# A change to a kernel

A Trainium2 kernel in raw Bass. Each change is traced through the code before it is run; then its result is given, and at the end why.

## The inputs

From the reference program:

~~~python
kernel_name = 'mk_conv_attn_hybrid_d4_conv_nchw128_r4_6cc230'
~~~

The reference program's inputs, by name, type and shape:

~~~text
x: float32 [32, 32, 16, 16]
L0_conv_g: float32 [32]
L0_conv_w_qkv: float32 [384, 32]
L0_conv_mem_kv: float32 [2, 4, 32, 4]
L0_conv_w_out: float32 [32, 128]
L0_conv_b_out: float32 [32]
L1_conv_weight_comp: float32 [32, 169]
L1_conv_kpe: float32 [1, 1, 51, 51]
L2_attn_v_matrix: float32 [4, 8, 1, 32, 32]
L2_attn_q_matrix: float32 [4, 8, 1, 32, 32]
L2_ffn_router_w: float32 [32, 8]
L2_ffn_router_b: float32 [8]
L2_ffn_expert_w: float32 [8, 32, 32]
L2_ffn_expert_b: float32 [8, 32]
L3_attn_Wq: float32 [32, 32]
L3_attn_bq: float32 [32]
L3_attn_Wk: float32 [32, 32]
L3_attn_bk: float32 [32]
L3_attn_Wv: float32 [32, 32]
L3_attn_bv: float32 [32]
L3_attn_Wu: float32 [32, 64]
L3_attn_bu: float32 [64]
L3_attn_pos_w: float32 [1023]
L3_attn_ln_gamma: float32 [64]
L3_attn_ln_beta: float32 [64]
L3_attn_Wf: float32 [64, 32]
L3_attn_bf: float32 [32]
L3_ffn_ffn_w1: float32 [33, 19, 32, 128]
L3_ffn_ffn_b1: float32 [33, 19, 128]
L3_ffn_ffn_w2: float32 [33, 19, 128, 32]
L3_ffn_ffn_b2: float32 [33, 19, 32]
L3_ffn_wq: float32 [33, 19, 32, 32]
L3_ffn_wk: float32 [33, 19, 32, 32]
L3_ffn_wv: float32 [33, 19, 32, 32]
L3_ffn_wo: float32 [33, 19, 32, 32]
L3_ffn_attn_mask: bool [33, 19]
L3_ffn_ffn_mask: bool [33, 19]
~~~

## The kernel

This version passes the check below. Parts that the changes do not touch are left out, as marked.

~~~python
import concourse.bass as bass
import numpy as np
from concourse import mybir
from contextlib import ExitStack
F32 = mybir.dt.float32
BF16 = mybir.dt.bfloat16
I32 = mybir.dt.int32
ALU = mybir.AluOpType
ACT = mybir.ActivationFunctionType
AXX = mybir.AxisListType.X
B, C, H, W = 32, 32, 16, 16
N = H * W
J, G = 4, 8
S = N // 128
COLS = G * N
CH = 512
NCH = COLS // CH
QN = 4
NQ = N // QN
HEADS, DH = 4, 32
MEM = 4
KS, CONV_P = 51, 13
R = H - 1
CLASSES = 9
CLASS0 = 2
CLASS_SPANS = [(-15, -8), (-7, -4), (-3, -2), (-1, -1), (0, 0), (1, 1), (2, 3), (4, 7), (8, 15)]
LAYERS, ZHEADS = 4, 8
# ... lines 28 to 34 stand in the diff
class Mem:
    pass
def gather_squares(pe, m, bank, sq, g, first, final):
    for q in range(QN):
        mm = pe.matmul(m.ps[32 * q:32 * q + 32, bank, 0:NQ], m.gather[:, g, :],
                       sq[:, g * N + q * NQ:g * N + (q + 1) * NQ], start=first, stop=final)
    return mm
SPREAD_SETS = ((0, 0, G // 2), (4, G // 2, G))
BANKS_FREE = NCH // 2
def spread_rows(pe, m, spread):
    for bank, g0, g1 in SPREAD_SETS:
# ... lines 46 to 51 left out
def spread_chunk(m, k):
    bank, g0, g1 = SPREAD_SETS[k // BANKS_FREE]
    at = (2 * k - g0) * NQ
# ... lines 55 to 60 left out
def token_norm(m, sem, name, parts, outs, eps, mean_w, gamma=None, ready=None):
# ... lines 62 to 71 left out
    ps = m.ps
# ... lines 73 to 104 left out
    def run_act(act):
# ... lines 106 to 110 left out
        act.activation(m.rstd[:, NQ:2 * NQ], ps[:, NCH, 0:NQ], ACT.Sqrt, bias=eps,
                       scale=1.0 / (C * n)).then_inc(std_ready, 1)
# ... lines 113 to 123 left out
def instance_norm(nc, m, sem, name, src, dst, src_loaded, beside_sp, first_act=None, beside_pool=None, then_act=None,
# ... lines 125 to 130 left out
    with nc.Block() as block:
        @block.vector
        def _(dve):
            for g in range(G):
                if src_loaded and g % 2 == 0:
                    dve.wait_ge(src_loaded[g // 2], 16)
                dve.bn_stats(m.bst[:, 6 * g:6 * g + 6], src[:, g * N:(g + 1) * N]).then_inc(stats, 1)
# ... lines 138 to 141 left out
            dve.reciprocal(m.inv8[:, :], m.std8[:, :]).then_inc(inv, 1)
            dve.wait_ge(inv, 1)
            for g in range(G):
                c = slice(g * N, (g + 1) * N)
                dve.tensor_scalar(dst[:, c], src[:, c], m.bag[:, 2 * g:2 * g + 1], m.inv8[:, g:g + 1],
                                  ALU.subtract, ALU.mult).then_inc(done, 1)
        @block.scalar
        def _(act):
# ... lines 150 to 152 left out
            act.activation(m.std8[:, :], m.bag[:, 1:2 * G:2], ACT.Sqrt, bias=m.eps[:, 0:1]).then_inc(std, 1)
# ... lines 154 to 162 left out
        if beside_pe:
            @block.tensor
            def _(pe):
# ... lines 166 to 191 stand in the diff
    qsum_ready = sem("la_qsum_ready")
    qinv_ready = sem("la_qinv_ready")
# ... lines 194 to 232 stand in the diff
                    mm = gather_squares(pe, m, 4, m.tmpB, g, g == 0, g == G - 1)
            mm.then_inc(norm2_ready, 1)
            pe.wait_ge(inv_ready, 2)
# ... lines 236 to 324 stand in the diff
            dve.reciprocal(m.rstd[:, 0:NQ], m.rstd[:, NQ:2 * NQ]).then_inc(inv_ready, 1)
            for k in range(NCH):
                c = slice(k * CH, (k + 1) * CH)
# ... lines 328 to 384 stand in the diff
                dve.wait_ge(out_ready, k + 1)
                dve.scalar_tensor_tensor(m.x[:, c], ps[:, k, :], m.bout[:, 0:1], m.x[:, c],
                                         ALU.add, ALU.add).then_inc(added, 1)
        @block.scalar
        def _(act):
            for k in range(NCH):
                c = slice(k * CH, (k + 1) * CH)
# ... lines 392 to 432 stand in the diff
            sp.dma_start(m.scratch_w, m.wclass[:, :, :]).then_inc(m.classes_stored, 16)
            sp.wait_ge(m.classes_stored, 16)
            sp.wait_ge(qt_copied, UN)
            for half, dst in enumerate((m.bl, m.br)):
                for q in range(8):
                    src = bass.AP(tensor=m.scratch_w.tensor, offset=m.scratch_w.offset + (q + half) * (2 * R + 1),
                                  ap=[[1, W], [CLASSES * (2 * R + 1), C], [1, W]])
# ... lines 440 to 463 stand in the diff
    zt = m.tmpA
    T = m.big
# ... lines 466 to 470 left out
    turned = sem("cv_turned")
    turned_copied = sem("cv_turned_copied")
# ... lines 473 to 480 left out
    with nc.Block() as block:
        @block.sync
        def _(sp):
            sp.wait_ge(turned_copied, 1)
            last = d.pos_w.shape[0] - 1
# ... lines 486 to 498 left out
        def _(pe):
# ... lines 500 to 504 left out
            pe.matmul(ps[:, 4, :], m.exchange[:, :], m.kmat_rev[:, :, :].rearrange("p s n -> p (s n)"),
                      start=True, stop=True).then_inc(turned, 1)
# ... lines 507 to 519 left out
            pe.matmul(ps[:, 5, :], m.exchange[:, :], m.relt[:, :, :].rearrange("p s n -> p (s n)"),
                      start=True, stop=True).then_inc(turned, 1)
# ... lines 522 to 565 left out
def linear_transformer(nc, m, sem):
    ps = m.ps
# ... lines 568 to 591 left out
    def half(t, hf):
# ... lines 593 to 721 left out
    ps = m.ps
# ... lines 723 to 797 left out
            def step(ins):
                nonlocal n
                ins.then_inc(steps, 1)
                n += 1
                dve.wait_ge(steps, n)
# ... lines 803 to 859 left out
    ps = m.ps
# ... lines 861 to 868 left out
    v_ready = sem("sa_v_ready")
# ... lines 870 to 880 left out
    order = [(g, h, jp) for g in range(G) for h in range(AH) for jp in range(2)]
# ... lines 882 to 884 left out
    LAG = 6
    def rows_of(j):
        return slice(32 * j, 32 * j + 32)
# ... lines 888 to 1100 left out
def routed_blocks(nc, m, sem):
    ps = m.ps
# ... lines 1103 to 1120 left out
    def rows_of(j):
        return slice(32 * j, 32 * j + 32)
# ... lines 1123 to 1132 left out
    def in_turns(eng, regs, body, turns=2):
# ... lines 1134 to 1145 left out
    with nc.Block() as block:
# ... lines 1147 to 1170 left out
        def _(pe):
            regs = registers(pe, "pe")
            def body(p):
# ... lines 1174 to 1233 left out
                def project(k, bank):
                    pe.wait_ge(old["z2_copied"], k + 1)
                    pe.matmul(ps[:, bank, :], m.sabd[:, :], h[:, k * CH:(k + 1) * CH],
                              start=True, stop=True).then_inc(sg["u_ready"], 1)
# ... lines 1238 to 1287 left out
                def feed_forward():
                    pe.wait_ge(sg["up_loaded"], 16)
                    def up(w):
                        k, j = divmod(w, J)
                        rows = slice(32 * j, 32 * j + 32)
# ... lines 1293 to 1337 left out
        def _(act):
            regs = registers(act, "act")
            def body(p):
                sg = sets[p]
                def attention():
# ... lines 1343 to 1345 left out
                    def copy_values(k, bank):
                        act.wait_ge(sg["vt_ready"], k + 1)
                        act.activation(vtok[:, k * CH:(k + 1) * CH], ps[:, bank, :], ACT.Copy).then_inc(sg["vt_copied"], 1)
# ... lines 1349 to 1364 left out
                def down(k):
                    act.wait_ge(sg["z2_ready"], k + 1)
                    act.activation(h[:, k * CH:(k + 1) * CH], ps[:, 7 - k % 2, :], ACT.Identity,
                                   bias=m.b2[:, p:p + 1]).then_inc(sg["z2_copied"], 1)
# ... lines 1369 to 1395 left out
        def _(pool):
# ... lines 1397 to 1399 left out
            def body(p):
                sg, old = sets[p], sets[1 - p]
                def split(g):
                    mx = m.mx[:, g, :].rearrange("p (j s) -> p s j", s=S)
                    part = [m.parts[:, g % 2, :, :, 3 * g + i] for i in range(3)]
# ... lines 1405 to 1407 left out
                    pool.tensor_copy(part[0], mx).then_inc(sg["parts"], 1)
                    pool.wait_ge(sg["parts"], 4 * g + 1)
                    pool.tensor_tensor(m.left[:, :, :], mx, part[0], ALU.subtract).then_inc(sg["parts"], 1)
                    pool.wait_ge(sg["parts"], 4 * g + 2)
                    pool.tensor_copy(part[1], m.left[:, :, :]).then_inc(sg["parts"], 1)
                    pool.wait_ge(sg["parts"], 4 * g + 3)
                    pool.tensor_tensor(part[2], m.left[:, :, :], part[1], ALU.subtract).then_inc(sg["parts"], 1)
                def normalise(g):
                    pool.wait_ge(sg["inv_done"], g + 1)
                    pool.tensor_tensor(h[:, g * N:(g + 1) * N], m.yz[:, g, 0:N], m.yz[:, g, N:2 * N],
                                       ALU.mult).then_inc(sg["y_done"], 1)
# ... lines 1419 to 1437 left out
        def _(dve):
            regs = registers(dve, "dve")
            def choose(p, again=True):
                n = 0
                def step(ins):
                    nonlocal n
                    ins.then_inc(ctl, 1)
                    n += 1
                    dve.wait_ge(ctl, n)
# ... lines 1447 to 1456 left out
                st = m.state[:, 4 * p:4 * p + 3]
# ... lines 1458 to 1534 left out
    with nc.Block() as block:
        @block.vector
        def _(dve):
            for k in range(NCH):
                c = slice(k * CH, (k + 1) * CH)
                dve.tensor_tensor(m.x[:, c], m.x[:, c], h[:, c], ALU.add).then_inc(added, 1)
# ... lines 1541 to 1548 left out
def place(nc, m, ctx):
    def sb(name, shape, dt=F32):
        return ctx.enter_context(nc.sbuf_tensor(name, shape, dt))
    m.ps = ctx.enter_context(nc.psum_tensor("ps", [128, 8, CH], F32))
    R_ = sb("R", [128, 4 * B * N])
    P_ = sb("P", [128, 2 * COLS])
    Q_ = sb("Q", [128, 2 * COLS])
    m.x = sb("x", [128, COLS])
    m.z = sb("z", [128, COLS])
    m.tmpA = sb("tmpA", [128, COLS])
    m.tmpB, m.rstd = Q_[:, 0:COLS], Q_[:, COLS:2 * COLS]
    def view(at, names, dims, dt=F32, base=R_):
        size = 1
        for d in dims:
            size *= d
        t = base[:, at:at + (size // 2 if dt == BF16 else size)]
        if dt != F32:
            t = t.bitcast(dt)
        if len(dims) == 1:
            return t
        letters = "abcde"[:len(dims)]
        kw = {letters[i]: dims[i] for i in range(1, len(dims))}
# ... lines 1571 to 1579 stand in the diff
    m.qv = view(at, "", [LAYERS * ZHEADS * (128 + 32)])
    m.qbd = view(at, "", [LAYERS, ZHEADS, 128]); at += LAYERS * ZHEADS * 128
# ... lines 1582 to 1588 left out
    at = 3 * r + COLS + 1024
# ... lines 1590 to 1592 left out
    at = 0
# ... lines 1594 to 1611 left out
    m.atab = view(3 * r, "", [512])
    m.sel = view(3 * r, "", [G, 128], BF16)
    m.parts = view(3 * r + 1792, "", [2, S, J, 32], BF16)
    m.mrow = view(3 * r + 2048, "", [2, N], BF16)
    m.mx = view(3 * r + 2304, "", [G, J * S])
    m.left = view(3 * r + 2368, "", [S, J])
    m.z1 = view(2 * r - 8 * CH, "", [8, CH])
    def packed(t, dims_of):
        out, at = [], 0
        for dims in dims_of:
            out.append(view(at, "", dims, base=t))
            at += int(np.prod(dims))
# ... lines 1624 to 1631 stand in the diff
     m.bet, m.bu, m.bf, m.bqk, m.wqkbd, m.wvbd, m.rwbd, m.wubd, m.wfbd, revop, revstep, m.hcol) = packed(
        m.lasting, [[128], [128], [128], [AH, 32], [32], [E], [J], [E], [C], [C], [2], [2], [2], [1], [2],
# ... lines 1634 to 1637 left out
    m.identb = sb("identb", [128, 128], BF16)
    m.blkmean = sb("blkmean", [128, 128])
    m.blkmean64 = sb("blkmean64", [128, 128])
# ... lines 1641 to 1643 left out
    m.gs = sb("gs", [128, 1])
    m.small = sb("small", [128, 4])
    m.warm = sb("warm", [1, 1])
    m.bst = sb("bst", [128, 6 * G])
    m.bag = sb("bag", [128, 2 * G])
# ... lines 1649 to 1659 stand in the diff
    m.bl = view(3 * r, "", [C, W])
    m.br = view(3 * r + CH, "", [C, W])
    m.bparts = (view(0, "", [3, CH], BF16, base=P_), view(3 * r + 3200, "", [3, CH], BF16))
    m.onehot = (view(3 * r + 3200 + 768, "", [23 * W], BF16), view(3 * r + 3200 + 768 + 192, "", [23 * W], BF16))
# ... lines 1664 to 1668 left out
    at = COLS + 12 * N + 6 * CH + 2 * N
# ... lines 1670 to 1675 left out
    m.b1 = sb("b1", [128, 2])
    m.b2 = sb("b2", [128, 2])
    m.state = sb("state", [1, 8], I32)
    m.packed = sb("packed", [1, 1], I32)
# ... lines 1680 to 1687 left out
    m.base = view(2 * r + 5120, "", [NB + 1, NOPS])[0:1]
# ... lines 1689 to 1693 left out
def load_first(nc, m, sem, d):
    x_loaded = [sem(f"ld_x_loaded_{k}") for k in range(NCH)]
    set_up = sem("ld_set_up")
    def start_sp(sp):
        src = d.x.rearrange("(g j) c n -> (j c) g n", j=J)
        for k in range(NCH):
            sp.dma_start(m.x[:, k * CH:(k + 1) * CH].rearrange("p (g n) -> p g n", g=2),
                         src[:, 2 * k:2 * k + 2, :]).then_inc(x_loaded[k], 16)
        for s in range(S):
            for y in range(H // S):
                first = KS // 2 - R
                src = toeplitz_rows(d.kpe, (first + y + (S - 1 - s) * (H // S)) * KS + first, 1,
# ... lines 1706 to 1717 stand in the diff
        pool.memset(m.eps[:, 1:2], EPS_A).then_inc(set_up, 1)
        pool.memset(m.ones32[:, :], 1.0).then_inc(set_up, 1)
        pool.memset(m.lim[:, :], float(SPAN)).then_inc(set_up, 1)
    instance_norm(nc, m, sem, "gn0", m.x, m.z, x_loaded, start_sp, start_act, set_values)
def load_second(nc, m, sem, d):
    def start(sp):
        sp.dma_start(m.qv[:, :], d.qv).then_inc(m.loaded, 16)
        sp.dma_start(m.ew4[:, :, :], d.ew4).then_inc(m.loaded, 16)
        sp.dma_start(m.sele32[:, :, :], d.sele).then_inc(m.loaded, 16)
        sp.dma_start(m.masks[:, :, :], d.masks).then_inc(m.loaded, 16)
        sp.wait_ge(m.loaded_kpe, 16 * S * (H // S))
    cast = sem("l2_cast")
    left = sem("l2_left")
    rest = [t[:, :, :].rearrange("p c x -> p (c x)") for t in (m.bl, m.br)]
    def first_parts(act):
        for s, t in enumerate((m.ol, m.orr)):
            act.activation(m.onehot[s][:, :], t[:, :], ACT.Copy).then_inc(cast, 1)
        act.wait_ge(m.loaded_classes, 16 * 16)
        for s in range(2):
            act.activation(m.bparts[s][:, 0, :], rest[s], ACT.Copy).then_inc(cast, 1)
    def second_parts(act):
        for s in range(2):
            act.wait_ge(left, s + 1)
            act.activation(m.bparts[s][:, 1, :], rest[s], ACT.Copy).then_inc(cast, 1)
    def leave(pool):
        pool.wait_ge(m.loaded_classes, 16 * 16)
        for s in range(2):
            pool.wait_ge(cast, s + 3)
            pool.tensor_tensor(rest[s], rest[s], m.bparts[s][:, 0, :], ALU.subtract).then_inc(left, 1)
        for s in range(2):
            pool.wait_ge(cast, s + 5)
            pool.tensor_tensor(m.bparts[s][:, 2, :], rest[s], m.bparts[s][:, 1, :], ALU.subtract).then_inc(left, 1)
    instance_norm(nc, m, sem, "gn1", m.x, m.z, None, start, first_parts, leave, second_parts,
                  lambda pe: keep_busy(pe, m, 7, 8))
def prepare(dve, m, made):
    n = 0
    def step(ins):
        nonlocal n
# ... lines 1756 to 1763 stand in the diff
        step(dve.tensor_copy(m.ebpart[:, i, :], m.ebrep[:, :]))
        step(dve.tensor_tensor(m.ebrep[:, :], m.ebrep[:, :], m.ebpart[:, i, :], ALU.subtract))
        step(dve.tensor_tensor(m.ebbd[:, i, :].rearrange("p (j c) -> p j c", j=J),
                               m.ebpart[:, i, None, :].broadcast_to([128, J, C]),
# ... lines 1768 to 1778 left out
    base = m.base[:, :, :]
# ... lines 1780 to 1785 left out
def conv_attn_hybrid(nc, d):
    m = Mem()
    with ExitStack() as ctx:
        def stages(*runs, last=False):
            sems = []
            with ExitStack() as own:
                def sem(name):
                    sems.append(own.enter_context(nc.semaphore(name)))
                    return sems[-1]
# ... lines 1795 to 1815 left out
        m.scratch_w = nc.dram_tensor("scratch_w", [C, CLASSES, 2 * R + 1], F32, kind="Internal").ap()
# ... lines 1817 to 1820 left out
        m.loaded = ctx.enter_context(nc.semaphore("loaded"))
        m.loaded_classes = ctx.enter_context(nc.semaphore("loaded_classes"))
        m.classes_stored = ctx.enter_context(nc.semaphore("classes_stored"))
# ... lines 1824 to 1828 left out
def constants():
    import numpy as np
    p = np.arange(128)
    f = np.float32
# ... lines 1833 to 1839 stand in the diff
           "hcol": (p[:, None] % 32 // AHD == np.arange(AH)[None, :]).astype(f),
           "revop": (64 - np.arange(NOPS))[None, :].astype(f),
           "revstep": (64 - np.arange(NB + 1))[None, :].astype(f)}
    part, j, e = p // 32, p // E % J, p % E
# ... lines 1844 to 1849 left out
    own = (p[:, None] // C == b[None, :] % J)[:, None, :] & (b[None, None, :] // J == np.arange(G)[None, :, None])
# ... lines 1851 to 1858 left out
    for name, first, lo in (("ol", 0, -R), ("orr", 1, -R + 8)):
# ... lines 1860 to 1866 left out
def kernel(**inputs):
# ... lines 1868 to 1872 left out
    def tile(t):
        return np.tile(t, (J, 1))
# ... lines 1875 to 1879 left out
    def rows(t, n=128):
        return np.repeat(t.reshape(1, -1), n, axis=0)
    def below(t):
        return np.concatenate([t, np.zeros((128 - t.shape[0], t.shape[1]), t.dtype)])
    c = constants()
    eb, ew = a["L2_ffn_expert_b"], a["L2_ffn_expert_w"]
# ... lines 1886 to 1892 stand in the diff
               c["jmask"], rows(a["L2_ffn_router_b"]), np.tile(eb, (128 // E, 1)), rows(a["L3_attn_bv"]),
               tile(a["L3_attn_ln_gamma"].reshape(2, C).T), tile(a["L3_attn_ln_beta"].reshape(2, C).T),
               tile(a["L3_attn_bu"].reshape(2, C).T), tile(a["L3_attn_bf"].reshape(C, 1)),
# ... lines 1896 to 1929 left out
~~~

## The check

Each version is built for the chip and then run in the instruction-level simulator with its race detector on. The run must end, and the outputs must be finite and agree with the reference within bounds. A version can fail by a data race, a semaphore race, a deadlock, NaN or inf, wrong values, a read of memory that it has not written, or a refusal by the build. The simulator fills memory that was never written with NaN and refuses most reads of bytes that still belong to an earlier tile.

## Change 1, to the kernel above

~~~diff
--- before.py
+++ after.py
@@ -28,7 +28,7 @@
 E = 8
 AH, AHD = 4, 8
 NB, NOPS, HID = 33, 19, 128
-EARLY = 128 + 2 * 23 * W + 384 + C + MEM + 128 + B + 2 + CONV_P ** 2
+EARLY = 128 + 2 * 23 * W + 384 + C + MEM + 128 + MEM + 2 + CONV_P ** 2
 LASTING = 3 * 128 + AH * 32 + 32 + E + J + E + 2 * C + 9 + 7 * 128 + J * E + NOPS + NB + 1 + AH
 TOP, SPAN = 64, 8192
 EPS_GN, EPS_T, EPS_A = 1e-5, 1e-5, 1e-3
@@ -166,26 +166,40 @@
                 beside_pe(pe)
 def linear_attention(nc, m, sem):
     ps = m.ps
-    UN = G // 2 * J
-    LAG = 8
-    ek, ekt, vt, qt, qf = m.r0, m.r1, m.r2, m.r3, m.r0
-    xn = m.tmpA
+    UN = G * S
+    RND = 4
+    xn, ek, qt, qf = m.tmpA, m.ek, m.qtok, m.r0
     squared = sem("la_squared")
     norm2_ready = sem("la_norm2_ready")
     norm_ready = sem("la_norm_ready")
     inv_ready = sem("la_inv_ready")
     spread = sem("la_spread")
     w_scaled = sem("la_w_scaled")
+    wo_spread = sem("la_wo_spread")
+    wvo_ready = sem("la_wvo_ready")
+    wvo_made = sem("la_wvo_made")
     xn_ready = sem("la_xn_ready")
-    proj_ready = sem("la_proj_ready")
-    wvq_made = sem("la_wvq_made")
     classes = sem("la_classes")
+    ones_set = sem("la_ones_set")
+    memmax_ready = sem("la_memmax_ready")
+    memexp_done = sem("la_memexp_done")
+    mem_ready = sem("la_mem_ready")
+    mem_copied = sem("la_mem_copied")
+    w2mem_ready = sem("la_w2mem_ready")
+    w2mem_copied = sem("la_w2mem_copied")
+    kproj_ready = sem("la_kproj_ready")
     kmax_ready = sem("la_kmax_ready")
-    knegmax_ready = sem("la_knegmax_ready")
+    km_ready = sem("la_km_ready")
+    parts = sem("la_parts")
+    turned = sem("la_turned")
+    turned_copied = sem("la_turned_copied")
+    f_done = sem("la_f_done")
+    memterm = sem("la_memterm")
+    v_ready = sem("la_v_ready")
+    v_copied = sem("la_v_copied")
+    k_ready = sem("la_k_ready")
     kexp_done = sem("la_kexp_done")
-    kt_ready = sem("la_kt_ready")
-    kt_copied = sem("la_kt_copied")
-    v_copied = sem("la_v_copied")
+    q_ready = sem("la_q_ready")
     qmax_ready = sem("la_qmax_ready")
     qsub_done = sem("la_qsub_done")
     qexp_done = sem("la_qexp_done")
@@ -194,39 +208,32 @@
     qnorm_done = sem("la_qnorm_done")
     qt_ready = sem("la_qt_ready")
     qt_copied = sem("la_qt_copied")
-    memmax_ready = sem("la_memmax_ready")
-    memshift_done = sem("la_memshift_done")
-    memexp_done = sem("la_memexp_done")
-    memsum = sem("la_memsum")
-    memt_ready = sem("la_memt_ready")
-    memt_copied = sem("la_memt_copied")
-    memv_masked = sem("la_memv_masked")
-    ctx_ready = sem("la_ctx_ready")
-    ctx_copied = sem("la_ctx_copied")
     w2_ready = sem("la_w2_ready")
+    w2_summed = sem("la_w2_summed")
+    kinv_ready = sem("la_kinv_ready")
     w2_scaled = sem("la_w2_scaled")
     out_ready = sem("la_out_ready")
     added = sem("la_added")
-    order = [("k", u) for u in range(UN)] + [(p, u) for u in range(UN) for p in ("q", "v")]
-    def bank_free(eng, w):
-        if w >= 4:
-            p, u = order[w - 4]
-            if p == "k":
-                eng.wait_ge(kexp_done, 2 * (u + 1))
-            elif p == "v":
-                eng.wait_ge(v_copied, u + 1)
-            else:
-                eng.wait_ge(qsub_done, u + 1)
-    def unit(u):
-        return u % 4, 2 * (u // 4)
-    def tile(t, u):
-        g, s = divmod(u, S)
-        return t[:, :, :].rearrange("p (j g) n -> p j g n", j=J)[:, :, g, s * 128:(s + 1) * 128]
+    W2_BANKS = ((4, 0, 15), (5, 15, 30), (6, 30, 32))
+    def rows_of(j):
+        return slice(32 * j, 32 * j + 32)
+    def tokens(u):
+        return slice(u * 128, (u + 1) * 128)
     def by_head(t):
         return t.rearrange("p (j h) -> p j h", j=J)
+    def q_unit(u):
+        return qt[:, u, :, :].rearrange("p j (h d) -> p j h d", h=HEADS)
+    def q_bank(u):
+        i = u % RND
+        return ps[:, 0:4, i * 128:(i + 1) * 128].rearrange("p j (h d) -> p j h d", h=HEADS)
+    def q_stat(t, u):
+        return t[:, 16 * u:16 * u + 16]
     with nc.Block() as block:
         @block.tensor
         def _(pe):
+            pe.wait_ge(wo_spread, 1)
+            pe.matmul(ps[:, 7, 0:128], m.wvt[:, :], m.wobd[:, :], start=True, stop=True)
+            pe.matmul(ps[0:MEM, 7, 128:256], m.memvt[:, :], m.wobd[:, :], start=True, stop=True).then_inc(wvo_ready, 1)
             for k in range(NCH):
                 pe.wait_ge(squared, k + 1)
                 for g in (2 * k, 2 * k + 1):
@@ -236,89 +243,126 @@
             spread_rows(pe, m, spread)
             pe.wait_ge(w_scaled, 1)
             pe.wait_ge(xn_ready, NCH)
-            def project(w):
-                p, u = order[w]
-                j, g = unit(u)
-                rows = slice(32 * j, 32 * j + 32)
-                bank_free(pe, w)
-                if p == "k":
-                    mm = pe.matmul(ps[:, w % 4, :], m.wqkv[rows, 128:256], xn[rows, g * N:(g + 2) * N],
-                                   start=True, stop=True)
-                else:
-                    if w == UN:
-                        pe.wait_ge(wvq_made, 2)
-                    mm = pe.matmul(ps[:, w % 4, :], xn[:, u * 128:(u + 1) * 128], m.wvq[:, "vq".index(p), :],
-                                   start=True, stop=True)
-                mm.then_inc(proj_ready, 1)
-            def transposes(p, u):
-                j, g = unit(u)
-                if p == "k":
-                    if u >= 4:
-                        pe.wait_ge(kt_copied, u - 3)
-                    pe.wait_ge(kexp_done, 2 * (u + 1))
-                    src, ready = ek, kt_ready
-                else:
-                    if u < 4:
-                        pe.wait_ge(kt_copied, UN)
-                    else:
-                        pe.wait_ge(qt_copied, u - 3)
-                    pe.wait_ge(qnorm_done, u + 1)
-                    src, ready = qt, qt_ready
-                for q in range(4):
-                    b, s = (j * G + g + q // 2, q % 2) if p == "k" else (q * G + u // S, u % S)
-                    mm = pe.transpose(ps[:, 4 + u % 4, q * 128:(q + 1) * 128],
-                                      src[:, b, s * 128:(s + 1) * 128], m.ident[:, :])
-                mm.then_inc(ready, 1)
-            for w in range(3 * UN + LAG):
-                if w < 3 * UN:
-                    project(w)
-                if 4 <= w < UN + 4:
-                    transposes("k", w - 4)
-                if w == UN + 5:
-                    pe.wait_ge(memexp_done, 1)
-                    pe.wait_ge(kt_copied, UN)
-                    pe.transpose(ps[:, 4, 0:128], m.em[:, :], m.ident[:, :]).then_inc(memt_ready, 1)
-                if w == UN + 6:
-                    pe.wait_ge(memt_copied, 1)
-                if w >= UN + LAG and (w - UN - LAG) % 2 == 0:
-                    transposes("q", (w - UN - LAG) // 2)
-            pe.wait_ge(memv_masked, 1)
+            pe.wait_ge(wvo_made, 2)
+            def key_maxima(w):
+                j, g = w % J, 2 * (w // J)
+                if w >= J:
+                    pe.wait_ge(kmax_ready, w - J + 1)
+                pe.matmul(ps[:, j, :], m.wqkv[rows_of(j), 128:256], xn[rows_of(j), g * N:(g + 2) * N],
+                          start=True, stop=True).then_inc(kproj_ready, 1)
+            def value_round(r):
+                if r:
+                    pe.wait_ge(v_copied, RND * r)
+                for i in range(RND):
+                    for j in range(J):
+                        mm = pe.matmul(ps[:, 4 + j, i * 128:(i + 1) * 128], xn[rows_of(j), tokens(RND * r + i)],
+                                       m.wvo[rows_of(j), :], start=True, stop=True)
+                mm.then_inc(v_ready, 1)
+            def key_round(r):
+                if r:
+                    pe.wait_ge(kexp_done, 2 * r)
+                for i in range(RND):
+                    u = RND * r + i
+                    for j in range(J):
+                        o = ps[:, 4 + j, i * 128:(i + 1) * 128]
+                        pe.matmul(o, m.lsel[rows_of(j), u // S, :], m.kmrow[rows_of(j), :], start=True, stop=False)
+                    for j in range(J):
+                        o = ps[:, 4 + j, i * 128:(i + 1) * 128]
+                        mm = pe.matmul(o, xn[rows_of(j), tokens(u)], m.wqkv[rows_of(j), 128:256],
+                                       start=False, stop=True)
+                mm.then_inc(k_ready, 1)
+            def query_round(r):
+                if r:
+                    pe.wait_ge(qsub_done, RND * r)
+                for i in range(RND):
+                    for j in range(J):
+                        mm = pe.matmul(ps[:, j, i * 128:(i + 1) * 128], xn[rows_of(j), tokens(RND * r + i)],
+                                       m.wqkv[rows_of(j), 0:128], start=True, stop=True)
+                mm.then_inc(q_ready, 1)
+            def query_transposes(u):
+                pe.wait_ge(qnorm_done, u + 1)
+                if u:
+                    pe.wait_ge(qt_copied, u)
+                for j in range(J):
+                    mm = pe.transpose(ps[:, 7, j * 128:(j + 1) * 128], qt[:, u, j, :], m.ident[:, :])
+                mm.then_inc(qt_ready, 1)
+            def context(first, end):
+                for bank, b0, b1 in W2_BANKS:
+                    for b in range(max(first, b0), min(end, b1)):
+                        g, j = divmod(b, J)
+                        for s in range(S):
+                            u = S * g + s
+                            for h in range(HEADS):
+                                mm = pe.matmul(ps[rows_of(h), bank, (b - b0) * 33:(b - b0 + 1) * 33],
+                                               ek[:, u, j, rows_of(h)], m.vtok1[u][:, j, h, :],
+                                               start=(s == 0), stop=(s == S - 1))
+                        if b == b1 - 1:
+                            mm.then_inc(w2_ready, 1)
+            for r in range(NCH):
+                for i in range(J):
+                    key_maxima(J * r + i)
+                value_round(r)
+            pe.wait_ge(kmax_ready, UN)
+            query_round(0)
+            pe.wait_ge(parts, 4)
             pe.wait_ge(v_copied, UN)
+            pe.transpose(ps[:, 4, 0:64].bitcast(BF16), m.kparts[:, :, :].rearrange("p j r -> p (j r)"),
+                         m.identb[:, :]).then_inc(turned, 1)
+            pe.wait_ge(memexp_done, 1)
+            pe.transpose(ps[0:MEM, 5, 0:128], m.kem[:, :], m.ident[:, :]).then_inc(mem_ready, 1)
+            pe.wait_ge(mem_copied, 1)
+            for h in range(HEADS):
+                mm = pe.matmul(ps[rows_of(h), 6, 0:33], m.kemt[:, rows_of(h)], m.memvo[:, h, :],
+                               start=True, stop=True)
+            mm.then_inc(w2mem_ready, 1)
+            pe.wait_ge(turned_copied, 1)
+            pe.wait_ge(w2mem_copied, 1)
+            key_round(0)
+            key_round(1)
+            query_round(1)
+            key_round(2)
+            key_round(3)
+            pe.wait_ge(ones_set, 1)
+            pe.wait_ge(kexp_done, 2 * NCH)
+            for u in range(0, 4):
+                query_transposes(u)
+            query_round(2)
+            context(0, 8)
+            for u in range(4, 8):
+                query_transposes(u)
+            query_round(3)
+            context(8, 16)
+            for u in range(8, 12):
+                query_transposes(u)
+            context(16, 32)
+            for u in range(12, 16):
+                query_transposes(u)
             pe.wait_ge(qsub_done, UN)
-            pe.wait_ge(qt_copied, UN)
-            for q in range(B // 4 + 2):
-                if q < B // 4:
-                    if q >= 4:
-                        pe.wait_ge(ctx_copied, q - 3)
-                    for i in range(4):
-                        b = 4 * q + i
-                        o = ps[:, q % 4, i * 128:(i + 1) * 128]
-                        for s in range(S):
-                            pe.matmul(o, vt[:, b, s * 128:(s + 1) * 128], ekt[:, b, s * 128:(s + 1) * 128],
-                                      start=(s == 0), stop=False)
-                        mm = pe.matmul(o, m.memv_b[:, b, :], m.emt[:, :], start=False, stop=True)
-                    mm.then_inc(ctx_ready, 1)
-                if q >= 2:
-                    pe.wait_ge(ctx_copied, q - 1)
-                    for b in range(4 * (q - 2), 4 * (q - 1)):
-                        mm = pe.matmul(ps[:, 4 + b // 16, (b % 16) * 32:(b % 16) * 32 + 32], m.ct[:, b, :],
-                                       m.wo[:, :], start=True, stop=True)
-            mm.then_inc(w2_ready, 1)
             pe.wait_ge(w2_scaled, 1)
             for k in range(NCH):
+                pe.wait_ge(qt_copied, 4 * (k + 1))
                 for h in range(2):
                     for j in range(J):
-                        b = j * G + 2 * k + h
-                        mm = pe.matmul(ps[32 * j:32 * j + 32, k, h * N:(h + 1) * N], m.w2[:, b, :], qf[:, b, :],
-                                       start=True, stop=True)
+                        g = 2 * k + h
+                        mm = pe.matmul(ps[rows_of(j), k, h * N:(h + 1) * N], m.w2[:, g * J + j, :],
+                                       qf[:, j * G + g, :], start=True, stop=True)
                 mm.then_inc(out_ready, 1)
         @block.vector
         def _(dve):
             own = sem("la_dve")
-            dve.tensor_reduce(m.small[:, 0:1], m.memk[:, :], AXX, ALU.max).then_inc(memmax_ready, 1)
+            dve.tensor_tensor(m.wobd[:, :].rearrange("p (h c) -> p h c", h=HEADS),
+                              m.wo[:, None, :].broadcast_to([128, HEADS, C]),
+                              m.blkone[:, 0:128:C].unsqueeze(2).broadcast_to([128, HEADS, C]),
+                              ALU.mult).then_inc(wo_spread, 1)
+            dve.tensor_reduce(m.small[:, 0:1], m.memk[:, :], AXX, ALU.max).then_inc(own, 1)
             dve.tensor_scalar(m.gs[:, :], m.gcol[:, :], float(C) ** 0.5, None, ALU.mult).then_inc(own, 1)
-            dve.wait_ge(own, 1)
+            dve.wait_ge(own, 2)
+            dve.tensor_scalar(m.small[:, 1:2], m.small[:, 0:1], -1.0, None, ALU.mult).then_inc(memmax_ready, 1)
             dve.tensor_scalar(m.wqkv[:, :], m.wqkv[:, :], m.gs[:, 0:1], None, ALU.mult).then_inc(w_scaled, 1)
+            dve.wait_ge(wvo_ready, 1)
+            dve.tensor_scalar(m.wvo[:, :], ps[:, 7, 0:128], m.gs[:, 0:1], None, ALU.mult).then_inc(wvo_made, 1)
+            dve.tensor_copy(m.memvo[:, :, 0:C], ps[0:MEM, 7, 128:256].rearrange("p (h c) -> p h c", h=HEADS))\
+                .then_inc(wvo_made, 1)
             dve.wait_ge(norm_ready, 1)
             dve.tensor_scalar(m.rstd[:, NQ:2 * NQ], m.rstd[:, NQ:2 * NQ], 1e-12, None, ALU.max).then_inc(inv_ready, 1)
             dve.wait_ge(inv_ready, 1)
@@ -328,57 +372,49 @@
                 dve.wait_ge(spread, k // BANKS_FREE + 1)
                 dve.tensor_tensor(by_quarter(xn[:, c]), by_quarter(m.z[:, c]), spread_chunk(m, k),
                                   ALU.mult).then_inc(xn_ready, 1)
-            dve.wait_ge(memmax_ready, 1)
-            for u in range(UN):
-                j, g = unit(u)
+            for w in range(UN):
+                j, g = w % J, 2 * (w // J)
                 b = j * G + g
-                dve.wait_ge(proj_ready, u + 1)
+                dve.wait_ge(kproj_ready, w + 1)
                 dve.tensor_reduce(m.kmax[:, b:b + 2], ps[:, j, :].rearrange("p (a n) -> p a n", a=2),
                                   AXX, ALU.max).then_inc(kmax_ready, 1)
-                dve.wait_ge(kmax_ready, u + 1)
-                dve.tensor_scalar(m.knegmax[:, b:b + 2], m.kmax[:, b:b + 2], m.small[:, 0:1], -1.0,
-                                  ALU.max, ALU.mult).then_inc(knegmax_ready, 1)
-            dve.wait_ge(knegmax_ready, UN)
-            dve.tensor_tensor(m.em[:, :].rearrange("p (b m) -> p b m", m=MEM),
-                              m.memk[:, None, :].broadcast_to([128, B, MEM]),
-                              m.knegmax[:, :, None].broadcast_to([128, B, MEM]), ALU.add).then_inc(memshift_done, 1)
-            def normalise(u):
-                q = tile(qt, u).rearrange("p j (h d) -> p j h d", h=HEADS)
-                st = slice(16 * u, 16 * u + 16)
+            dve.wait_ge(kmax_ready, UN)
+            dve.tensor_scalar(m.kmax[:, :], m.kmax[:, :], m.small[:, 0:1], None, ALU.max).then_inc(km_ready, 1)
+            def subtract_maxima(u):
+                dve.tensor_reduce(by_head(q_stat(m.qmax, u)), q_bank(u), AXX, ALU.max).then_inc(qmax_ready, 1)
+                dve.wait_ge(qmax_ready, u + 1)
+                dve.tensor_tensor(q_unit(u), q_bank(u),
+                                  by_head(q_stat(m.qmax, u)).unsqueeze(3).broadcast_to([128, J, HEADS, DH]),
+                                  ALU.subtract).then_inc(qsub_done, 1)
+            def invert_sums(u):
                 dve.wait_ge(qexp_done, u + 1)
-                dve.tensor_reduce(by_head(m.qsum[:, st]), q, AXX, ALU.add).then_inc(qsum_ready, 1)
+                dve.tensor_reduce(by_head(q_stat(m.qsum, u)), q_unit(u), AXX, ALU.add).then_inc(qsum_ready, 1)
                 dve.wait_ge(qsum_ready, u + 1)
-                dve.reciprocal(m.qinv[:, st], m.qsum[:, st]).then_inc(qinv_ready, 1)
-            for u in range(UN):
-                p = ps[:, (UN + 2 * u) % 4, :].rearrange("p (j h d) -> p j h d", j=J, d=DH)
-                st = slice(16 * u, 16 * u + 16)
-                dve.wait_ge(proj_ready, UN + 2 * u + 1)
-                dve.tensor_reduce(by_head(m.qmax[:, st]), p, AXX, ALU.max).then_inc(qmax_ready, 1)
-                dve.wait_ge(qmax_ready, u + 1)
-                q = tile(qt, u).rearrange("p j (h d) -> p j h d", h=HEADS)
-                dve.tensor_tensor(q, p, by_head(m.qmax[:, st]).unsqueeze(3).broadcast_to([128, J, HEADS, DH]),
-                                  ALU.subtract).then_inc(qsub_done, 1)
-                if u >= 1:
-                    normalise(u - 1)
-            normalise(UN - 1)
-            dve.wait_ge(memexp_done, 1)
-            dve.tensor_reduce(m.memsum[:, :], m.em[:, :].rearrange("p (b m) -> p b m", m=MEM), AXX,
-                              ALU.add).then_inc(memsum, 1)
-            dve.wait_ge(memsum, 1)
-            dve.wait_ge(kexp_done, 2 * UN)
-            dve.tensor_tensor(m.ksum[:, :], m.ksum[:, :], m.memsum[:, :], ALU.add).then_inc(memsum, 1)
-            dve.wait_ge(memsum, 2)
-            dve.reciprocal(m.ksum[:, :], m.ksum[:, :]).then_inc(memsum, 1)
-            dve.wait_ge(memsum, 3)
-            dve.tensor_scalar(m.ksum[:, :], m.ksum[:, :], float(DH) ** -0.5, None, ALU.mult).then_inc(memsum, 1)
-            dve.wait_ge(m.classes_stored, 16)
-            for q in range(B // 4):
-                dve.wait_ge(ctx_ready, q + 1)
-                dve.tensor_tensor(m.ct[:, 4 * q:4 * q + 4, :], ps[:, q % 4, :].rearrange("p (b d) -> p b d", b=4),
-                                  m.blkone[:, None, :].broadcast_to([128, 4, 128]), ALU.mult).then_inc(ctx_copied, 1)
-            dve.wait_ge(memsum, 4)
-            dve.wait_ge(w2_ready, 1)
-            dve.tensor_tensor(m.w2[:, :, :], ps[:, 4:6, :].rearrange("p a (b c) -> p (a b) c", c=C),
+                dve.reciprocal(q_stat(m.qinv, u), q_stat(m.qsum, u)).then_inc(qinv_ready, 1)
+            for r in range(NCH):
+                dve.wait_ge(q_ready, r + 1)
+                for i in range(RND):
+                    subtract_maxima(RND * r + i)
+                    if r == 0 and i == 0:
+                        dve.wait_ge(turned, 1)
+                        dve.tensor_copy(m.kmrow[:, :], ps[:, 4, 0:64].bitcast(BF16)).then_inc(turned_copied, 1)
+                        dve.wait_ge(mem_ready, 1)
+                        dve.tensor_copy(m.kemt[:, :], ps[0:MEM, 5, 0:128]).then_inc(mem_copied, 1)
+                        dve.wait_ge(w2mem_ready, 1)
+                        dve.tensor_copy(m.w2mem[:, :], ps[:, 6, 0:33]).then_inc(w2mem_copied, 1)
+                for i in range(RND):
+                    invert_sums(RND * r + i)
+            dve.wait_ge(memterm, 2)
+            for n, (bank, b0, b1) in enumerate(W2_BANKS):
+                dve.wait_ge(w2_ready, n + 1)
+                dve.tensor_tensor(m.w2sum[:, b0:b1, :], ps[:, bank, 0:(b1 - b0) * 33].rearrange("p (b c) -> p b c", c=33),
+                                  m.kmem[:, b0:b1, :], ALU.add).then_inc(w2_summed, 1)
+            dve.wait_ge(w2_summed, 3)
+            dve.reciprocal(m.ksum[:, :].unsqueeze(2), m.w2sum[:, :, C:C + 1]).then_inc(kinv_ready, 1)
+            dve.wait_ge(kinv_ready, 1)
+            dve.tensor_scalar(m.ksum[:, :], m.ksum[:, :], float(DH) ** -0.5, None, ALU.mult).then_inc(kinv_ready, 1)
+            dve.wait_ge(kinv_ready, 2)
+            dve.tensor_tensor(m.w2[:, :, :], m.w2sum[:, :, 0:C],
                               m.ksum[:, :, None].broadcast_to([128, B, C]), ALU.mult).then_inc(w2_scaled, 1)
             for k in range(NCH):
                 c = slice(k * CH, (k + 1) * CH)
@@ -392,41 +428,43 @@
                 act.activation(m.tmpB[:, c], m.z[:, c], ACT.Square).then_inc(squared, 1)
             act.wait_ge(norm2_ready, 1)
             act.activation(m.rstd[:, NQ:2 * NQ], ps[:, 4, 0:NQ], ACT.Sqrt).then_inc(norm_ready, 1)
-            def copy_transposed(p, u):
-                j, g = unit(u)
-                b = j * G + g
-                if p == 0:
-                    act.wait_ge(kt_ready, u + 1)
-                    act.activation(ekt[:, b:b + 2, :].rearrange("p b n -> p (b n)"), ps[:, 4 + u % 4, :],
-                                   ACT.Copy).then_inc(kt_copied, 1)
-                else:
-                    act.wait_ge(qt_ready, u + 1)
-                    act.activation(tile(qf, u), ps[:, 4 + u % 4, :].rearrange("p (j n) -> p j n", j=J),
-                                   ACT.Copy).then_inc(qt_copied, 1)
-            for u in range(UN + 5):
-                if u < UN:
-                    j, g = unit(u)
-                    act.wait_ge(knegmax_ready, u + 1)
-                    for i in range(2):
-                        b = j * G + g + i
-                        act.activation(ek[:, b, :], ps[:, j, i * N:(i + 1) * N], ACT.Exp, bias=m.knegmax[:, b:b + 1],
-                                       accum_out=m.ksum[:, b:b + 1]).then_inc(kexp_done, 1)
-                if u >= 5:
-                    copy_transposed(0, u - 5)
-            act.wait_ge(memshift_done, 1)
-            act.activation(m.em[:, :], m.em[:, :], ACT.Exp).then_inc(memexp_done, 1)
-            for u in range(UN + 4):
-                if u < UN:
-                    act.wait_ge(qsub_done, u + 1)
-                    act.activation(tile(qt, u), tile(qt, u), ACT.Exp).then_inc(qexp_done, 1)
-                    act.wait_ge(proj_ready, UN + 2 * u + 2)
-                    act.activation(tile(vt, u), ps[:, (UN + 2 * u + 1) % 4, :].rearrange("p (j n) -> p j n", j=J),
-                                   ACT.Copy).then_inc(v_copied, 1)
-                if u == 2:
-                    act.wait_ge(memt_ready, 1)
-                    act.activation(m.emt[:, :], ps[:, 4, 0:128], ACT.Copy).then_inc(memt_copied, 1)
-                if u >= 4:
-                    copy_transposed(1, u - 4)
+            act.wait_ge(memmax_ready, 1)
+            act.activation(m.kem[:, :], m.memk[:, :], ACT.Exp, bias=m.small[:, 1:2]).then_inc(memexp_done, 1)
+            def copy_values(u):
+                i = u % RND
+                act.activation(m.vtok1[u][:, :, :, 0:C],
+                               ps[:, 4:8, i * 128:(i + 1) * 128].rearrange("p j (h c) -> p j h c", h=HEADS),
+                               ACT.Copy).then_inc(v_copied, 1)
+            def key_exponentials(r, a):
+                act.activation(ek[:, RND * r:RND * (r + 1), 2 * a:2 * a + 2, :].rearrange("p u j d -> p j u d"),
+                               ps[:, 4 + 2 * a:6 + 2 * a, :].rearrange("p j (u d) -> p j u d", u=RND),
+                               ACT.Exp).then_inc(kexp_done, 1)
+            def query_exponentials(u):
+                act.wait_ge(qsub_done, u + 1)
+                act.activation(qt[:, u, :, :], qt[:, u, :, :], ACT.Exp).then_inc(qexp_done, 1)
+            def copy_queries(u):
+                g, s = divmod(u, S)
+                act.wait_ge(qt_ready, u + 1)
+                act.activation(qf[:, :, :].rearrange("p (j g) n -> p j g n", j=J)[:, :, g, s * 128:(s + 1) * 128],
+                               ps[:, 7, :].rearrange("p (j n) -> p j n", j=J), ACT.Copy).then_inc(qt_copied, 1)
+            for r in range(NCH):
+                act.wait_ge(v_ready, r + 1)
+                for i in range(RND):
+                    copy_values(RND * r + i)
+            act.wait_ge(km_ready, 1)
+            act.activation(m.kfac[:, :], m.kmax[:, :], ACT.Exp, bias=m.small[:, 0:1], scale=-1.0).then_inc(f_done, 1)
+            for r in range(NCH):
+                act.wait_ge(k_ready, r + 1)
+                for a in range(2):
+                    key_exponentials(r, a)
+                for u in (2 * r, 2 * r + 1):
+                    query_exponentials(u)
+            for r in range(NCH):
+                for i in range(RND):
+                    copy_queries(RND * r + i)
+                if r + 2 < NCH:
+                    for i in range(RND):
+                        query_exponentials(RND * (r + 2) + i)
         @block.sync
         def _(sp):
             sp.wait_ge(classes, CLASSES)
@@ -440,24 +478,43 @@
                     sp.dma_start(dst[16 * q:16 * q + 16, :, :], src).then_inc(m.loaded_classes, 16)
         @block.gpsimd
         def _(pool):
-            pool.wait_ge(w_scaled, 1)
-            for i, at in enumerate((2 * 128, 0)):
-                pool.tensor_tensor(m.wvq[:, i, :].rearrange("p (j n) -> p j n", j=J),
-                                   m.wqkv[:, at:at + 128].unsqueeze(1).broadcast_to([128, J, 128]),
-                                   m.blkone[:, 0:128:C].unsqueeze(2).broadcast_to([128, J, 128]),
-                                   ALU.mult).then_inc(wvq_made, 1)
+            built = sem("la_pool")
+            pool.tensor_copy(m.identb[:, :], m.ident[:, :]).then_inc(built, 1)
+            pool.memset(m.memvo[:, :, C:C + 1], 1.0).then_inc(built, 1)
+            pool.memset(m.kparts[:, :, :], 0.0).then_inc(built, 1)
+            for u in range(UN):
+                last = pool.memset(m.vtok1[u][:, :, :, C:C + 1], 1.0)
+            last.then_inc(ones_set, 1)
             wc = m.wcomp[:, :].rearrange("c (a b) -> c a b", a=CONV_P)
             for q, (lo, hi) in enumerate(CLASS_SPANS):
                 n = hi - lo + 1
                 pool.tensor_copy(m.wclass[:, :, R - hi:R - lo + 1],
                                  wc[:, CLASS0:CLASS0 + CLASSES, CLASS0 + q:CLASS0 + q + 1]
                                  .broadcast_to([C, CLASSES, n])).then_inc(classes, 1)
-            pool.tensor_tensor(m.memv_b[:, :, :], m.memv[:, None, :].broadcast_to([128, B, 128]),
-                               m.memmask[:, :, None].broadcast_to([128, B, 128]), ALU.mult).then_inc(memv_masked, 1)
+            km = m.kmax[:, :].rearrange("p (j g) -> p j g", j=J)
+            left = m.kleft[:, :].rearrange("p (j g) -> p j g", j=J)
+            part = [m.kparts[:, :, i:3 * G:3] for i in range(3)]
+            pool.wait_ge(built, 3)
+            pool.wait_ge(km_ready, 1)
+            pool.tensor_copy(part[0], km).then_inc(parts, 1)
+            pool.wait_ge(parts, 1)
+            pool.tensor_tensor(left, km, part[0], ALU.subtract).then_inc(parts, 1)
+            pool.wait_ge(parts, 2)
+            pool.tensor_copy(part[1], left).then_inc(parts, 1)
+            pool.wait_ge(parts, 3)
+            pool.tensor_tensor(part[2], left, part[1], ALU.subtract).then_inc(parts, 1)
+            pool.wait_ge(f_done, 1)
+            pool.wait_ge(w2mem_copied, 1)
+            for half in range(2):
+                g = slice(half * G // 2, (half + 1) * G // 2)
+                pool.tensor_tensor(m.kmem[:, half * B // 2:(half + 1) * B // 2, :].rearrange("p (g j) c -> p g j c", j=J),
+                                   m.kfac[:, :].rearrange("p (j g) -> p g j", j=J)[:, g, :].unsqueeze(3)
+                                   .broadcast_to([128, G // 2, J, 33]),
+                                   m.w2mem[:, None, None, :].broadcast_to([128, G // 2, J, 33]),
+                                   ALU.mult).then_inc(memterm, 1)
             for u in range(UN):
-                q = tile(qt, u).rearrange("p j (h d) -> p j h d", h=HEADS)
                 pool.wait_ge(qinv_ready, u + 1)
-                pool.tensor_tensor(q, q, by_head(m.qinv[:, 16 * u:16 * u + 16]).unsqueeze(3)
+                pool.tensor_tensor(q_unit(u), q_unit(u), by_head(q_stat(m.qinv, u)).unsqueeze(3)
                                    .broadcast_to([128, J, HEADS, DH]), ALU.mult).then_inc(qnorm_done, 1)
 def peripheral_convolution(nc, m, sem, d):
     ps = m.ps
@@ -1571,9 +1628,25 @@
         return t.rearrange(f"p ({' '.join(letters)}) -> p {' '.join(letters)}", **kw)
     r = B * N
     m.r0, m.r1, m.r2, m.r3 = (view(i * r, "", [B, N]) for i in range(4))
-    m.memv_b = view(0, "", [B, 128], base=P_)
-    m.wvq = view(COLS + 1024, "", [2, 512], base=Q_)
-    m.ct = view(0, "", [B, 128], base=Q_)
+    m.ek = view(r, "", [G * S, J, 128])
+    m.qtok = view(3 * r, "", [G * S, J, 128])
+    m.vtok1 = [view(2 * r + u * 528, "", [J, HEADS, 33]) for u in range(G * S - 1)] + [
+        view(1536, "", [J, HEADS, 33], base=P_)]
+    m.lsel = view(1024, "", [G, 128], BF16, base=P_)
+    m.lsel32 = view(1024, "", [G * 64], base=P_)
+    at = 2064
+    m.kparts = view(at, "", [J, 32], BF16, base=P_); at += 64
+    m.kleft = view(at, "", [B], base=P_); at += B
+    m.kmrow = view(at, "", [128], BF16, base=P_); at += 64
+    m.wobd = view(at, "", [128], base=P_); at += 128
+    m.wvo = view(at, "", [128], base=P_); at += 128
+    m.memvo = view(at, "", [HEADS, 33], base=P_)[0:MEM]; at += HEADS * 33
+    m.kem = view(at, "", [MEM], base=P_); at += MEM
+    m.kemt = view(at, "", [128], base=P_)[0:MEM]; at += 128
+    m.w2mem = view(at, "", [33], base=P_); at += 33
+    m.kfac = view(at, "", [B], base=P_); at += B
+    m.kmem = view(0, "", [B, 33], base=Q_)
+    m.w2sum = view(B * 33, "", [B, 33], base=Q_)
     m.big = view(0, "", [S, H, CH])
     m.co = view(3 * r + 4608, "", [C // 4, N])
     at = 2 * r
@@ -1624,8 +1697,8 @@
         assert at == t.shape[1]
         return out
     m.early = sb("early", [128, EARLY])
-    (m.exchange, m.ol, m.orr, m.wqkv, m.wo, m.memk, m.memv, m.memmask, m.gcol, m.bout, wcomp) = packed(
-        m.early, [[128], [23 * W], [23 * W], [384], [C], [MEM], [128], [B], [1], [1], [CONV_P * CONV_P]])
+    (m.exchange, m.ol, m.orr, m.wqkv, m.wo, m.memk, m.wvt, m.memvt, m.gcol, m.bout, wcomp) = packed(
+        m.early, [[128], [23 * W], [23 * W], [384], [C], [MEM], [128], [MEM], [1], [1], [CONV_P * CONV_P]])
     m.wcomp = wcomp[0:C]
     m.lasting = sb("lasting", [128, LASTING])
     (m.ident, m.blkone, m.causal, m.headmask, m.ident32, m.rank, m.jmask, m.rb, m.ebrep, m.bv, m.gam,
@@ -1649,11 +1722,7 @@
     m.std8 = sb("std8", [128, G])
     m.inv8 = sb("inv8", [128, G])
     m.kmax = sb("kmax", [128, B])
-    m.knegmax = sb("knegmax", [128, B])
     m.ksum = sb("ksum", [128, B])
-    m.memsum = sb("memsum", [128, B])
-    m.em = m.blkmean
-    m.emt = m.blkmean64
     m.qmax, m.qsum, m.qinv = (m.z[:, i * 256:(i + 1) * 256] for i in range(3))
     m.w2 = view(0, "", [B, C], base=P_)
     m.wclass = view(COLS + 512, "", [CLASSES, 2 * R + 1], base=Q_)[0:C]
@@ -1706,12 +1775,13 @@
                                     (W, [[KS, H], [1, W]]))
                 sp.dma_start(m.kmat_rev[16 * y:16 * y + 16, s, :].rearrange("p (y x) -> p y x", y=H),
                              src).then_inc(m.loaded_kpe, 16)
-        sp.wait_ge(m.loaded, 16 * 4)
+        sp.wait_ge(m.loaded, 16 * 5)
     def start_act(act):
         act.dma_start(m.gather[:, :, :], d.gather).then_inc(m.loaded, 16)
         act.dma_start(m.scatter[:, :, :], d.scatter).then_inc(m.loaded, 16)
         act.dma_start(m.early[:, :], d.early).then_inc(m.loaded, 16)
         act.dma_start(m.lasting[:, :], d.lasting).then_inc(m.loaded, 16)
+        act.dma_start(m.lsel32[:, :], d.atab).then_inc(m.loaded, 16)
         act.wait_ge(set_up, 4)
     def set_values(pool):
         pool.memset(m.eps[:, 0:1], EPS_GN).then_inc(set_up, 1)
@@ -1756,8 +1826,7 @@
         ins.then_inc(made, 1)
         n += 1
         dve.wait_ge(made, n)
-    dve.wait_ge(m.loaded, 16 * 8)
-    step(dve.tensor_copy(m.identb[:, :], m.ident[:, :]))
+    dve.wait_ge(m.loaded, 16 * 9)
     step(dve.tensor_scalar(m.blkmean[:, :], m.blkone[:, :], 1.0 / C, None, ALU.mult))
     step(dve.tensor_scalar(m.blkmean64[:, :], m.blkone[:, :], 0.5 / C, None, ALU.mult))
     for i in range(3):
@@ -1833,7 +1902,6 @@
     out = {"ident": np.eye(128, dtype=f),
            "blkone": (p[:, None] // 32 == p[None, :] // 32).astype(f),
            "causal": (p[:, None] <= p[None, :]).astype(f),
-           "memmask": (p[:, None] // MEM == np.arange(B)[None, :]).astype(f),
            "exchange": np.eye(128, dtype=f)[::-1],
            "ident32": (p[:, None] % 32 == np.arange(32)[None, :]).astype(f),
            "rank": np.broadcast_to(np.arange(E, 0, -1), (128, E)).astype(f),
@@ -1886,7 +1954,7 @@
     wu, wf = a["L3_attn_Wu"], a["L3_attn_Wf"]
     early = [c["exchange"], c["ol"], c["orr"], tile(a["L0_conv_w_qkv"].T), a["L0_conv_w_out"].T,
              a["L0_conv_mem_kv"][0].reshape(HEADS * DH, MEM),
-             np.tile(a["L0_conv_mem_kv"][1].transpose(2, 0, 1).reshape(MEM, HEADS * DH), (B, 1)), c["memmask"],
+             np.tile(a["L0_conv_w_qkv"][2 * HEADS * DH:], (1, J)), a["L0_conv_mem_kv"][1].reshape(HEADS * DH, MEM),
              tile(a["L0_conv_g"].reshape(C, 1)), tile(a["L0_conv_b_out"].reshape(C, 1)),
              below(a["L1_conv_weight_comp"])]
     lasting = [c["ident"], c["blkone"], c["causal"], c["headmask"].reshape(128, -1), c["ident32"], c["rank"],
~~~

### Trace

1. Hunks in order.
   - `EARLY` swaps `B` for `MEM`.
   - `linear_attention` gets new semaphores, `UN = G * S` = 16 and `RND = 4`.
   - PE: `wvo` product in bank 7, key maxima in banks 0-3, value and key rounds in banks 4-7, query rounds in banks 0-3, query transposes in bank 7, context in banks 4-6.
   - DVE: `wobd`, `wvo`, `memvo`, `kmax`, query softmax, `w2sum`, `w2`.
   - ACT: `kem`, `vtok1`, `kfac`, `ek`, query exponentials and copies.
   - Pool: `identb`, ones columns, `kparts`, `kmem`, query scaling.
   - `place` lays new views over R, P and Q; `early` is repacked; `knegmax`, `memsum`, `em` and `emt` go.
   - `load_first` adds a DMA into `lsel32` and waits for 5; `prepare` waits for 9 and no longer makes `identb`; `memmask` goes.

2. Early packing. The old tail `MEM,128,B,1,1` becomes `MEM,128,MEM,1,1`, matching `EARLY`. `np.tile(w_qkv[256:], (1, J))` is [128,128], with rows (head, d) and columns (j, c). `mem_kv[1].reshape(128, MEM)` keeps (h, d, m), the order implied by the removed `transpose(2, 0, 1)`. The DMA data agrees with the names.

3. Load counts. Five ACT DMAs increment `m.loaded`, and SP waits for 80 in the block. `load_second` adds four more, so `prepare` waits for 144 = 16·9. Each wait is the full total of what was issued. `lsel32` is 512 fp32 columns at P[1024:1536], the same bytes as `lsel` [8,128] BF16. `d.atab` already feeds `m.atab`, 512 wide and overlaid by `m.sel` [G,128] BF16. Its values lie in lines left out; the sign of the selector cannot be read here.

4. Space in R, with r = 8192: `qf` 0..r, `ek` 16·4·128 = 8192 at r, fifteen `vtok1` units of 528 = 7920 at 2r, `qtok` 8192 at 3r. In P: `w2` 0..1024, `lsel` to 1536, last `vtok1` to 2064, then `kparts` 2128, `kleft` 2160, `kmrow` 2224, `wobd` 2352, `wvo` 2480, `memvo` 2612, `kem` 2616, `kemt` 2744, `w2mem` 2777, `kfac` 2809, under 4096. In Q: `kmem` 0..1056, `w2sum` 1056..2112; `wclass` sits at 2560..2839. The removed `classes_stored` wait guarded `ct`, which covered all of Q. Does anything now overwrite `wclass` while it is being stored? `w2sum` ends at 2112, so no.

5. Does `w2sum`/`kmem` strike live `tmpB` or `rstd`? `w2sum` touches `rstd[:, 0:64]`, read by the spread matmuls, which precede `xn_ready`; `kmem` waits for `f_done`, itself after all maxima. Both old contents are dead.

6. Do the class DMAs strike `qtok`? `bl` starts at 3r and `br` at 3r + CH. SP does `sp.wait_ge(qt_copied, UN)`, and the sixteenth copy follows the last transpose that reads `qt`. Closed.

7. First PE work. `wo_spread` is waited for, then two groups write bank 7. DVE reads both after `wvo_ready`, and PE waits for `wvo_made` 2 before `value_round(0)`. The second `start` clears bits, not data. `memvt` gives [4,128], copied to partitions 0-3 of `memvo`; its ones column comes from Pool, and PE later waits for `parts` 4, which Pool reaches only after `built` 3. `identb` and the zeroed `kparts` close the same way.

8. Key maxima: w = 0..3 use banks 0..3; w = 4 waits for `kmax_ready` 1, w = 15 for 12, always the previous reader of that bank. Value round 1 waits for `v_copied` 4. `spread_chunk` reads are over by `xn_ready` 4.

9. Key round accumulation. For each i, bank 4+j gets `lsel` with `start=True`, then the fp32 projection with `start=False`. Could a `start` cut off an open group? The Trainium skill on PSUM says it clears the whole bank on the written quadrants. Each bank has one open group at a time: i closes in all four banks before i+1 opens. Row tile j always goes to bank 4+j, so row tiles never share a bank. Round r waits for `kexp_done` 2r; round 0 for `turned_copied` and `w2mem_copied`, the latter chained after `mem_copied`.

10. Is the bf16 transpose legal? Output `ps[:, 4, 0:64].bitcast(BF16)` has 128 unit-step elements, even and aligned, so the pairwise slots land correctly. Row 32j+3g+i of `kmrow` holds part i, the layout of `m.parts` in the routed stage. Rows 24..31 of each group are zeroed by the memset.

11. Memory term: `kem` = exp(memk − memmax), `kfac` = exp(memmax − km) with bias `small[:, 0:1]` and scale −1, exponent at most 0. Their product is exp(memk − km), matching the key shift. `kmem` is ordered (g j), as `divmod(b, J)` orders context, and output uses `m.w2[:, g * J + j]`. Column C gives the denominator, inverted and scaled by DH^-0.5.

12. Context: 15·33 = 495 columns fit a bank. For block b, s = 0 opens in quadrant h, s = 1 closes it, before b+1 starts there. Increments fall at b = 14, 29, 31; DVE waits for 1, 2, 3. `ones_set` comes from the last of sixteen Pool memsets; the queue is FIFO on each core and completion needs all eight, so it covers the earlier ones. Pool's column C and ACT's columns 0:C are disjoint bytes.

13. Deadlock trace. DVE unit 0 needs `q_ready` 1, which precedes PE's wait for `parts`. It then waits for `turned`, `mem_ready` and `w2mem_ready`, each issued by PE in that order. ACT rounds 0 and 1 exponentiate queries 0..3, freeing `invert_sums(0..3)`; PE's `query_round(1)` needs only `qsub_done` 4. ACT round 3 handles queries 6 and 7; then copies 0..3 wait for transposes, which need Pool's `qnorm_done`, reachable after `memterm`. Queries 8..11 need `query_round(2)`, issued before transposes 4..7. Queries 12..15 need `query_round(3)`, issued after transposes 4..7, whose copies precede those exponentials on ACT. Copies 8..11 follow and no cycle forms. Output k waits for `qt_copied` 4(k+1), exactly units 4k..4k+3.

14. Bank 7: transpose u waits for `qt_copied` u, and the first comes after `kexp_done` 8. Banks 0-3 are rewritten by output only after `qsub_done` 16. DVE adds one PSUM input to one SBUF input; Pool touches SBUF only.

15. The forecast is a pass. The riskiest new access is the bf16 selector inside a fp32 group, closed by one open group per bank under `start=True, stop=False`; remaining doubt is the unseen selector values and any unseen user of a removed name.

Verdict before the run: it passes the check (chance of passing: 80 in 100).

### Result

The version passed the check.

## Why change 1 passed

A near version deadlocked:

~~~text
DeadlockException: Deadlock detected!
simulate(): machine quiescent with 45 timeline(s) still parked — deadlock:
  core 0 I-1042: parked on SemWait { wait: SyncWait { sync_type: semaphore, id: 144, ant_name: Some("la_q_ready"), wait_mode: sem_ge_imm, wait_value: Some(3), wait_reg: None }, receive_overhead_ns: 7 }
  core 0 I-1183: parked on SemWait { wait: SyncWait { sync_type: semaphore, id: 146, ant_name: Some("la_qsub_done"), wait_mode: sem_ge_imm, wait_value: Some(9), wait_reg: None }, receive_overhead_ns: 8 }
[cut]
~~~

From that version to this one:

~~~diff
--- before.py
+++ after.py
@@ -460,8 +460,10 @@
                 for u in (2 * r, 2 * r + 1):
                     query_exponentials(u)
-            for u in range(UN):
-                copy_queries(u)
-                if 8 + u < UN:
-                    query_exponentials(8 + u)
+            for r in range(NCH):
+                for i in range(RND):
+                    copy_queries(RND * r + i)
+                if r + 2 < NCH:
+                    for i in range(RND):
+                        query_exponentials(RND * (r + 2) + i)
         @block.sync
         def _(sp):
~~~

The tightest place is the query pipeline, where PE, DVE and ACT wait on one another in a ring. PE issues `query_round(2)` only after `query_transposes(u)` for 0..3, and from `u` = 1 each transpose does `pe.wait_ge(qt_copied, u)`. ACT is one in-order stream, so `query_exponentials(8)`, which needs `qsub_done` 9, must stand behind copies 0..2, since transpose 3 needs `qt_copied` 3. The loop `for i in range(RND): copy_queries(RND * r + i)` ahead of `query_exponentials(RND * (r + 2) + i)` puts it there. The next trip repeats this: copies 3..6 release transposes 4..7, after which `query_round(3)` feeds 12..15.

The near version ran `copy_queries(0)` and then `query_exponentials(8)`. Its message shows a wait on `la_qsub_done` for 9, which matches that exponential, and one on `la_q_ready` for 3, which is DVE's wait before unit 8. By the code, transposes 0 and 1 can go and transpose 2 needs `qt_copied` 2. `copy_queries(1)` is stuck behind the exponential, so PE never reaches `query_round(2)`. PE's own parked wait is not in the printed part of the message; it is likely this one.

The rule comes from the code: an in-order stream may not wait for work that depends on its own later instructions.

On a chip. No chip run of this version is shown, and a pass in the simulator leaves that open.

The trace in hindsight. The forecast was right. Step 13 decided it: it walked the ring and found that "no cycle forms". Step 13 is thin at the critical link: for queries 8..11 it says only "issued before transposes 4..7", and does not join `query_round(2)` to transposes 0..3 and the copies that free them. It does make that join for 12..15. Step 15 names the bf16 selector as the riskiest access, while the near version's run shows the ACT order was the tight place. Steps 3 and 11 rest on selector values in left-out lines; the pass in the simulator settles that doubt and the one about unseen users of removed names, for the check only.

To carry over. When a change interleaves two kinds of work on one in-order engine, list for each blocking wait which instructions on the other engines must run first, and check that none of them needs a later instruction of the same stream.
